# A change to a kernel

A Trainium2 kernel in raw Bass. Each change is traced through the code before it is run; then its result is given, and at the end why.

## The inputs

From the reference program:

~~~python
kernel_name = 'mk_gps_d1_gnn_r32_6f88d7'
~~~

The reference program's inputs, by name, type and shape:

~~~text
x: float32 [625, 256]
src: int32 [20625]
dst: int32 [20625]
edge_attr_64: float32 [20625, 64]
L0_gnn_Wn: float32 [3, 256, 256]
L0_gnn_bn: float32 [3, 256]
L0_gnn_We: float32 [3, 64, 256]
L0_gnn_be: float32 [3, 256]
L0_gnn_Wc: float32 [3, 512, 256]
L0_gnn_bc: float32 [3, 256]
L0_gnn_gamma: float32 [3, 256]
L0_gnn_beta: float32 [3, 256]
L0_mix_t: float32 [4]
L0_mix_w_qkv: float32 [256, 384]
L0_mix_mem_kv: float32 [2, 4, 32, 4]
L0_mix_w_out: float32 [128, 256]
L0_mix_b_out: float32 [256]
L0_mix_g_out: float32 [256]
L0_mix_g_pre: float32 [256]
L0_ffn_w1s: float32 [255, 256]
L0_ffn_b1s: float32 [255]
L0_ffn_w2s: float32 [255, 256, 256]
L0_ffn_b2s: float32 [255, 256]
~~~

## The kernel

This version passes the check below. Parts that the changes do not touch are left out, as marked.

~~~python
import numpy as np
import concourse.bass as bass
from concourse import mybir
from contextlib import ExitStack
F32 = mybir.dt.float32
BF16 = mybir.dt.bfloat16
F16 = mybir.dt.float16
I32 = mybir.dt.int32
ALU = mybir.AluOpType
ACT = mybir.ActivationFunctionType
AX = mybir.AxisListType
N = 625
D = 256
TP = 128
NT = 5
R = NT * TP
LAST = N - 4 * TP
DE = 64
EC = DE + 3
FULL = 2048
SPARE = R - N
EP = 125
EB = 2 * EP
NB = 83
EG = 6
NG = -(-NB // EG)
HR = 6
ED = 3
WX = 22
JX = WX * NT
BD = 512 // NT
E_TAIL = 6 * 512 + (N - 6 * BD) * NT
NL = 3
H, DH, MEM = 4, 32, 4
HID = H * DH
LEVELS = 8
NODES = 2 ** LEVELS - 1
LEAVES = 2 ** (LEVELS - 1)
WIN = 64
NW = 10
RING = 68
PAIRS = RING // 2
EARLY = 25
NS = 16
HEAD = 8
NLHS = 5
SUM_BANKS = (0, 1, 2, 3, 5, 6)
NSEC = 4
RU = 12
EPS_LN = 1e-5
EPS_NORM = 1e-12
SORTED = range(1, LEVELS)
ORDER = (6, 3, 1, 4, 7, 2, 5)
PLACE = {l: t for t, l in enumerate(ORDER)}
FIXED = {l: [n for n in range(2 ** l) if n < HEAD or n % 2] for l in SORTED}
MOVED = {l: 2 ** l - len(FIXED[l]) for l in SORTED}
UNITS = {l: MOVED[l] + NW - 1 for l in SORTED}
BASE = {l: sum(UNITS[m] for m in ORDER[:PLACE[l]]) for l in SORTED}
BASE2 = {l: sum(len(FIXED[m]) for m in ORDER[:PLACE[l]]) for l in SORTED}
PAIR0 = {l: sum(2 ** (m - 1) for m in ORDER[:PLACE[l]]) for l in SORTED}
U = sum(UNITS.values())
U2 = sum(len(f) for f in FIXED.values())
COLS = {l: slice(BASE[l], BASE[l] + UNITS[l]) for l in SORTED}
HALF = ((0, 512), (512, R))
LG_AT = ((5, 0), (5, NODES), (6, 0), (6, NODES), (7, 0))
B2_AT = tuple([(1, k) for k in range(2, 9)] + [(2, k) for k in range(4, 7)])
UPPER = [(l, k) for l in ORDER for k in range(UNITS[l]) if k < len(FIXED[l]) or (l, k) in B2_AT]
UP = {lk: n for n, lk in enumerate(UPPER)}
UP_FIXED = [UP[l, k] for l in ORDER for k in range(len(FIXED[l]))]
Z2_AT = ((4, 0), (7, 0), (5, 0), (4, D), (7, D))
TOP_V = (NW - 1) * WIN * 1025
TOP_PE = (RING - 1) * 4096 + (NW - 1) * D
class Chain:
    def __init__(self, eng, sem):
        self.eng, self.sem, self.n = eng, sem, 0
    def __call__(self, ins):
        ins.then_inc(self.sem, 1)
        self.n += 1
    def wait(self):
        self.eng.wait_ge(self.sem, self.n)
STEP_E = round(EB * N / ((NB - 0.5) * EB) * 2 ** 13)
SHIFT_E = 16
BASE_E = STEP_E // 2 - (WX - 1) * 2 ** 12 + SHIFT_E * 2 ** 13
def first_column(b):
    return max(0, min(N - WX, (b * STEP_E + BASE_E >> 13) - SHIFT_E))
def pieces(c0, c1, step):
    cuts = [c0] + [c for c in range(step, N, step) if c0 < c < c1] + [c1]
    return list(zip(cuts[:-1], cuts[1:]))
def rows(i):
    return TP if i < NT - 1 else LAST
def graph_layer(nc, x, src, dst, edge, Wn, bn, We, be, Wc, bc, gamma, beta, w_qkv, mem_kv, w_out, b_out, g_out,
                g_pre, w1s, b1s, w2s, b2s, out):
    ctx = ExitStack()
    with ctx:
        def sem(name):
            return ctx.enter_context(nc.semaphore(name))
        def sb(name, shape, dt=F32):
            return ctx.enter_context(nc.sbuf_tensor(name, shape, dt))
        def part(region, at, p, *dims):
            n = int(np.prod(dims))
            names = "abcd"[:len(dims)]
            flat = region[0:p, at:at + n]
            if len(dims) == 1:
                return flat
            return flat.rearrange(f"p ({' '.join(names)}) -> p {' '.join(names)}", **dict(zip(names, dims)))
        def part16(region, at, p, dt, *dims):
            n = int(np.prod(dims))
            names = "abcd"[:len(dims)]
            flat = region[0:p, at:at + n // 2].bitcast(dt)
            if len(dims) == 1:
                return flat
            return flat.rearrange(f"p ({' '.join(names)}) -> p {' '.join(names)}", **dict(zip(names, dims)))
        reg = sb("reg", [128, 25768 + 14232])
        xin = part(reg, 25768 + 12824, 128, NT, D)
        acc = sb("acc", [128, NT, D])
        vecT = sb("vecT", [128, 2, 13])
        vec_b = part(reg, 25768 + 11800, 128, 4 * D)
        gamma_b, beta_b, bout_b, gout_b = (vec_b[:, v * D:(v + 1) * D] for v in range(4))
        b1_b = sb("b1_b", [128, NODES])
        w1T = sb("w1T", [128, 2, 256])
        b2t = sb("b2t", [128, 2, D])
        w_root = sb("w_root", [128, 2, D])
        ident = sb("ident", [128, 128])
        ones = sb("ones", [128, 128])
        ones_b = sb("ones_b", [128, 128], BF16)
        zeros_b = sb("zeros_b", [128, 512], BF16)
# ... lines 127 to 134 left out
        w0_i = sb("w0_i", [NB, 2], I32)
        w0 = sb("w0", [NB, 2])
        lim = sb("lim", [NB, 2])
        tw = sb("tw", [NB, 3])
        tab_any = sb("tab_any", [1, 1], I32)
        anyf = sb("anyf", [1, 1])
        idxT = sb("idxT", [EP, 3, NB, 2])
        idxH = sb("idxH", [EP, 3, NB, 2], F16)
        baseT = sb("baseT", [EP, NB])
        stats = sb("stats", [128, NT, 6])
        mv = sb("mv", [128, NT, 2])
        rv = sb("rv", [128, 2, NT])
        rstd = sb("rstd", [128, NT])
        shares = sb("shares", [128, NT])
        epsc = sb("epsc", [128, NT])
# ... lines 150 to 166 left out
        reg_q = reg[:, 25768:]
# ... lines 168 to 196 left out
        z2_0 = part(reg_r, 21648, 128, NT, D)
        rest_0 = part(reg_r, 18576, 128, NT, D)
        parts_0 = [part16(reg_r, 23848 + 640 * q, 128, BF16, NT, D) for q in range(3)]
# ... lines 200 to 213 left out
        AT = part16(reg_q, 7680, 128, F16, NT, R)
# ... lines 215 to 220 left out
        ET = part(reg_q, 10880, 128, R)
# ... lines 222 to 226 left out
        leafb = path[:, :, LEAVES:2 * LEAVES]
        gw = part(reg_q, 2560, 128, NT, 256)
        side = part16(reg_q, 5120, 128, BF16, NT, 256, 2)
        onpath = part(reg_q, 5720, 128, NT, 256)
        xp = part16(reg_q, 7000, 128, BF16, 3, NT, D)
        Pm = part16(reg_q, 8920, 128, BF16, NT, R)
        root = part(reg_q, 10520, 128, NT, D)
        Gw = part(reg_w, 4420, NW - 1, LEAVES)
        cmp = part16(reg_w, 4550, NW - 1, BF16, 2, U)
        pre_i = reg_w[0:1, 4720:4720 + LEAVES].bitcast(I32)
        below_f = part(reg_m, 1024, 128, 128)
        sel = part16(reg_q, 13080, 3 * LEVELS, BF16, LEVELS, 128)
        first = part(reg_q, 13592, 1, U)
# ... lines 240 to 252 left out
        acc2 = part(reg_w, 2880, 128, NW * D // 2)
        second = part(reg_w, 4160, 128, NSEC, D // 2)
        os_ = part(reg_q, 7680, 128, NT, D)
        ps = ctx.enter_context(nc.psum_tensor("ps", [128, 8, 512], F32))
# ... lines 257 to 269 left out
        MADE = {n: i + 1 for i, n in enumerate((
# ... lines 271 to 280 left out
        P_ATT = {n: i + 1 for i, n in enumerate(("mkv", "kT", "kmax", "context", "sums", "qT", "values"))}
# ... lines 282 to 286 left out
        E_main, E_ready, p_c, c_ready, at_ready, at_ready_s, ET_ones, hc_ready = (sem(n) for n in (
            "E_main", "E_ready", "p_c", "c_ready", "at_ready", "at_ready_s", "ET_ones", "hc_ready"))
        AT_V = {b: n + 1 for n, b in enumerate((4, 6))}
        AT_S = {b: n + 1 for n, b in enumerate((0, 1, 2, 3, 5))}
        l_z2, l_z2e, l_y, l_r, l_sq, l_xh, l_t, l_hT = (sem(n) for n in (
            "l_z2", "l_z2e", "l_y", "l_r", "l_sq", "l_xh", "l_t", "l_hT"))
        l_hi, l_mid, l_lo = sem("l_hi"), sem("l_mid"), sem("l_lo")
        def y_of(l, i):
            return l * NT + i + 1 + l
        def hi_of(l, i):
            return 2 + (l - 1) * (NT + 1) + i
        def rest_of(l, i):
            return NT + 2 + (l - 1) * NT + i
        def mid_of(l, i):
            return 2 + (l - 1) * NT + i
        g_y, x1_ready = sem("g_y"), sem("x1_ready")
        x_cut, x_rest = sem("x_cut"), sem("x_rest")
        p_lg, v_side, s_abs, s_gw, path_ready, g_gw, p_root, s_root, g_acc = (sem(n) for n in (
            "p_lg", "v_side", "s_abs", "s_gw", "path_ready", "g_gw", "p_root", "s_root", "g_acc"))
        p_cnt, v_cnt, p_pre, v_pre, p_rk, v_rank, v_Pm, p_gwT, s_gwT = (sem(n) for n in (
            "p_cnt", "v_cnt", "p_pre", "v_pre", "p_rk", "v_rank", "v_Pm", "p_gwT", "s_gwT"))
        colp_ready, tabs_u, pool_tabs, below_ready = (sem(n) for n in ("colp_ready", "tabs_u", "pool_tabs", "below_ready"))
        TABS = {n: i + 1 for i, n in enumerate(("steps", "nodes", "addresses"))}
        p_sort, s_sort, p_rows, s_rows, p_spread, spread_read = (sem(n) for n in (
            "p_sort", "s_sort", "p_rows", "s_rows", "p_spread", "spread_read"))
# ... lines 312 to 314 left out
        def loads_of(p):
            return (in_ring[p % NS], 16 * (p // NS + 1))
        def level_of(p):
            return [l for l in ORDER if PAIR0[l] <= p][-1]
        def last_step(p):
            l = level_of(p)
            if MOVED[l] == 0:
                return BASE[l] + UNITS[l]
            return BASE[l] + max(p - PAIR0[l] + 6, HEAD + 1)
        def blocks(g):
            return range(g * EG, min((g + 1) * EG, NB))
        def registers(ap, engine, top):
            _, values = nc.values_load_multi_w_load_instructions(
                ap, engines=[engine], min_val=0, max_val=top,
                skip_runtime_bounds_check_because="tables of columns that are clamped where they are made")
            return values
        def within(value, top):
            return nc.s_assert_within(value, 0, top,
                                      skip_runtime_bounds_check_because="fields of packed tables, clamped where they are made")
        block = ctx.enter_context(nc.Block())
        def edge_group(e, g):
            to, sem_ = raw[:, g % ED, :].rearrange("p (b c) -> p b c", b=EG), in_ed[g % ED]
            n = len(blocks(g)) - (g == NG - 1)
            frm = edge[g * EG * EB:(g * EG + n) * EB, :].rearrange("(b p c) f -> p b (c f)", p=EP, c=2)
            e.dma_start(to[0:112, 0:n, :], frm[0:112]).then_inc(sem_, 16)
            e.dma_start(to[112:EP, 0:n, :], frm[112:EP]).then_inc(sem_, 16)
            if g == NG - 1:
                last = edge[(NB - 1) * EB:(NB - 1) * EB + EP, :]
                e.dma_start(to[0:63, n, 0:DE], last[0:EP:2]).then_inc(sem_, 16)
                e.dma_start(to[63:EP, n, 0:DE], last[1:EP:2]).then_inc(sem_, 16)
        def groups_to(d):
            return max(b for b in range(NB) if first_column(b) < d) // EG + 1
        def bank_full(e, b):
            if b < 5:
                e.wait_ge(edge_done, groups_to((b + 1) * BD))
            else:
                e.wait_ge(edges_end, 1)
        def raw_loaded(g):
            return (in_ed[g % ED], 32 * (g // ED + 1) + (32 if g == NG - 1 else 0))
        def at_bank(b):
            d0, d1 = b * BD, min((b + 1) * BD, N)
            return (AT[:, :, d0:d1].rearrange("p t d -> p d t"),
                    ps[:, b, 0:(d1 - d0) * NT].rearrange("p (d t) -> p d t", t=NT))
        @block.sync
        def _(e):
            for i in (1, 3):
                e.dma_start(xin[:, i, :], x[i * TP:(i + 1) * TP, :]).then_inc(in_x[i], 16)
            e.dma_start(vrow[12:13, :], g_pre.unsqueeze(0)).then_inc(in_vec, 16)
            for r, v in enumerate((bn, be, gamma, beta)):
                e.dma_start(vrow[3 * r:3 * r + 3, :], v).then_inc(in_vec, 16)
# ... lines 365 to 368 left out
            for j, v in ends:
                e.dma_start(idxi[80:NB - 1, j, :], v[80 * EB:(NB - 1) * EB].rearrange("(g e) -> g e", e=EB)
                            ).then_inc(in_idx, 16)
                for h in range(2):
                    cut = (NB - 1) * EB
                    e.dma_start(idxi[NB - 1:NB, j, h * EP:(h + 1) * EP], v[cut:cut + EP].unsqueeze(0)).then_inc(in_idx, 16)
            for l in range(NL):
                e.dma_start(wn[:, :, l, :], Wn[l].rearrange("(k p) d -> p k d", p=128)).then_inc(in_wn[l], 16)
                e.dma_start(wc[:, :, l, :], Wc[l].rearrange("(k p) d -> p k d", p=128)).then_inc(in_wc[l], 16)
                if l == 0:
                    e.wait_ge(made, MADE["rhs"])
                    e.dma_start(rhs_aug[EC - 1:EC, :, :], bc.unsqueeze(0)).then_inc(in_bc, 16)
                    e.dma_start(mkv[:, :, :], mem_kv.rearrange("s h d m -> (h d) s m")).then_inc(in_mkv, 16)
            for g in range(NL):
# ... lines 383 to 400 left out
            def pair(p):
                l = level_of(p)
                n0 = 2 ** l - 1 + 2 * (p - PAIR0[l])
                e.dma_start(ring[:, p % PAIRS, :].rearrange("p (n c) -> p n c", n=2),
                            w2s[n0:n0 + 2].rearrange("n (p k) d -> p n (k d)", p=128)
                            ).then_inc(in_ring[p % NS], 16)
            e.wait_ge(edges_end, 1)
            e.wait_ge(s_w1T, 1)
            for p in range((NODES - 1) // 2):
                if p == 23:
                    e.wait_ge(l_y, NT)
                if p == EARLY:
                    e.wait_ge(v_rank, 1)
                    e.wait_ge(x_rest, 4)
                    e.wait_ge(g_gw, 1)
                    e.wait_ge(s_root, NT)
                if p == EARLY + 5:
                    e.wait_ge(colp_ready, 1)
# ... lines 419 to 427 left out
            e.wait_ge(added, UP[B2_AT[-1]] + 1)
            e.dma_start(out[0:4 * TP, :].rearrange("(t p) d -> p t d", p=TP), acc[:, 0:NT - 1, :]).then_inc(s_acc, 16)
            e.dma_start(out[4 * TP:4 * TP + 112, :], acc[0:112, NT - 1, :]).then_inc(s_acc, 16)
            e.dma_start(out[4 * TP + 112:N, :], acc[112:LAST, NT - 1, :]).then_inc(s_acc, 16)
            e.wait_ge(s_acc, 48)
            e.wait_ge(s_out, 16 * NT)
        @block.gpsimd
        def _(e):
# ... lines 436 to 440 left out
            e.affine_select(out=ident[:, :], in_=ident[:, :], compare_op=ALU.not_equal, fill=1.0, base=0,
                            pattern=[[-1, 128]], channel_multiplier=1).then_inc(made, 1)
            e.memset(zeros_b[:, :], 0.0).then_inc(made, 1)
            e.memset(ones[:, :], 1.0).then_inc(made, 1)
            c(e.memset(lhs_e, 0.0))
# ... lines 446 to 495 left out
            e.wait_ge(ET_ones, 1)
            e.memset(AT[:, :, N:R], 0.0).then_inc(ET_ones, 1)
            e.wait_ge(acc_ready, 1)
            e.wait_ge(hc_ready, NT)
# ... lines 500 to 531 left out
            for q, parts in enumerate((slice(0, NT - 1), slice(NT - 1, NT))):
                e.wait_ge(x_cut, q + 1)
                e.tensor_tensor(rest[:, parts, :], xf[:, parts, :], xp[:, 0, parts, :], ALU.subtract).then_inc(x_rest, 1)
            e.wait_ge(path_ready, 1)
            for q, parts in enumerate((slice(0, NT - 1), slice(NT - 1, NT))):
                e.wait_ge(x_cut, q + 3)
                e.wait_ge(x_rest, q + 1)
                e.tensor_tensor(xp[:, 2, parts, :], rest[:, parts, :], xp[:, 1, parts, :], ALU.subtract).then_inc(x_rest, 1)
            e.wait_ge(s_gw, 1)
            e.tensor_tensor(onpath[:, :, 0:NODES], gw[:, :, 0:NODES], path[:, :, 1:NODES + 1], ALU.mult).then_inc(g_gw, 1)
            e.wait_ge(v_Pm, NT)
            for i in range(NT):
                e.wait_ge(s_root, i + 1)
                e.tensor_tensor(acc[:, i, :], acc[:, i, :], root[:, i, :], ALU.add).then_inc(g_acc, 1)
            c(e.memset(acc2, 0.0))
            e.wait_ge(tabs_u, TABS["addresses"])
            c.wait()
            for n, (l, k) in enumerate(UPPER):
                u = BASE[l] + k
                if k < len(FIXED[l]) and k % RU == 0:
                    offs = registers(tab_v[0:1, u:u + min(RU, len(FIXED[l]) - k)], mybir.EngineType.Pool, TOP_V)
                e.wait_ge(cleared, n + 1)
                if n >= 1:
                    e.wait_ge(added, n)
                if k < len(FIXED[l]):
                    to = acc2[:, bass.ds(within(offs[k % RU] >> 10, (NW - 1) * WIN) * (D // 2 // WIN), D // 2)]
                    e.tensor_tensor(to, to, second[:, (BASE2[l] + k) % NSEC, :], ALU.add).then_inc(added, 1)
                else:
                    i, half = divmod(B2_AT.index((l, k)), 2)
                    to = acc[half * WIN:(half + 1) * WIN, i, :]
                    e.tensor_tensor(to, to, consts[half * WIN:(half + 1) * WIN, :], ALU.add).then_inc(added, 1)
            e.wait_ge(tokens, 1)
            e.wait_ge(s_acc, 48)
            for j in range(NT):
                e.wait_ge(os_ready, 4 * (j // 2 + 1))
# ... lines 567 to 569 left out
        def _(e):
# ... lines 571 to 576 left out
            def features(g):
                if g == 0:
                    e.wait_ge(made, MADE["er_ones"])
                e.wait_ge(*raw_loaded(g))
                n = 2 * len(blocks(g)) - (g == NG - 1)
                e.copy(er[:, 2 * g * EG:2 * g * EG + n, 0:DE],
                       raw[:, g % ED, 0:n * DE].rearrange("p (n f) -> p n f", f=DE)).then_inc(er_ready, 1)
            def wn_T(l):
                e.wait_ge(p_wnT, l + 1)
                e.copy(WnT[:, l % 2, :, :], ps[:, 5, :].rearrange("p (f k) -> p f k", f=2)).then_inc(s_wnT, 1)
            def raug(l):
                e.wait_ge(p_raug, l + 1)
                e.copy(rhs_aug[0:66, l, :], ps[0:66, 6, 0:D]).then_inc(s_raug, 1)
            def w12(l):
                for k in range(2):
                    e.wait_ge(p_w12, 2 * l + k + 1)
                    e.copy(W12[:, k, l, :], ps[:, 4 + 3 * k, :]).then_inc(s_w12, 1)
            def z2_first(i):
                e.wait_ge(l_z2, i + 1)
                e.copy(z2_0[:, i, :], ps[:, Z2_AT[i][0], Z2_AT[i][1]:Z2_AT[i][1] + D]).then_inc(l_z2e, 1)
            e.wait_ge(made, MADE["ones"])
            c(e.activation(small[:, 0:1], ones[:, 0:1], ACT.Sqrt))
# ... lines 599 to 603 left out
            def token_T(i):
                e.wait_ge(p_xnT, i + 1)
                e.copy(hT[:, :, i * TP:(i + 1) * TP],
                       ps[:, 2 + i % 2, 0:2 * TP].rearrange("p (k t) -> p k t", k=2)).then_inc(s_hT, 1)
            def attend(i):
                e.wait_ge(p_qkv, i + 1)
                e.activation(qkv[:, i, :], ps[:, i % 2, 0:3 * HID], ACT.Copy,
                             scale=small[:, 24 + i:25 + i]).then_inc(s_qkv, 1)
# ... lines 612 to 629 left out
            e.wait_ge(tabs_e, 1)
            e.copy(baseT[:, :], ps[0:EP, 3, 2 * NB:3 * NB]).then_inc(idx_S, 1)
            features(0)
            w12(0)
# ... lines 634 to 648 left out
            e.wait_ge(p_w1T, 1)
            e.copy(w1T[:, :, 0:NODES], ps[:, 5, :].rearrange("p (k n) -> p k n", k=2)[:, :, 0:NODES]).then_inc(s_w1T, 1)
            e.wait_ge(p_att, P_ATT["qT"])
            c(e.copy(qT[:, 0:4 * TP], ps[:, 3, :]))
            e.copy(qT[:, 4 * TP:], ps[:, 6, 0:TP]).then_inc(s_qT, 1)
            for i in range(3):
                z2_first(i)
            features(4)
            for i in range(3, NT):
                z2_first(i)
            for i in range(NT):
                e.wait_ge(v_mo, i + 1)
                e.activation(sq[:, i, :], acc[:, i, :], ACT.Square,
                             accum_out=small[:, 1300 + i:1301 + i]).then_inc(s_sq, 1)
            e.wait_ge(s_sq, NT)
            e.activation(small[:, 1300:1300 + NT], small[:, 1300:1300 + NT], ACT.Sqrt).then_inc(s_sq, 1)
            e.copy(parts_0[0], z2_0).then_inc(l_hi, 1)
            def at_part(b):
                at_to, at_frm = at_bank(b)
                bank_full(e, b)
                e.copy(at_to, at_frm).then_inc(at_ready_s, 1)
            for g in range(5, NG):
                features(g)
                if g == 7:
                    e.wait_ge(l_z2e, NT + 1)
                    e.copy(parts_0[1], rest_0).then_inc(l_mid, 1)
                if g == 10:
                    at_part(0)
                if g == 12:
                    at_part(1)
            at_part(2)
            at_part(3)
# ... lines 681 to 683 left out
            def c_part(n):
                c0, c1 = HALF[n]
                e.wait_ge(p_c, n + 1)
                e.copy(c_row[:, c0:c1], ps[:, 7, 0:c1 - c0]).then_inc(c_ready, 1)
# ... lines 688 to 690 left out
            for l in range(NL):
                if l > 0:
                    def z2_mid(i):
                        e.wait_ge(l_z2e, rest_of(l, i))
                        e.copy(z2[1][:, i, :], z2_rest[:, i % 3, :]).then_inc(l_mid, 1)
                    for i in range(NT):
                        e.wait_ge(l_z2, l * NT + i + 1)
                        e.copy(z2[0][:, i, :], ps[:, i, 0:D]).then_inc(l_hi, 1)
                        if i >= 1:
                            z2_mid(i - 1)
                    z2_mid(NT - 1)
                    e.wait_ge(l_y, y_of(l, -1))
                    e.copy(rhs_aug[96:128, l, :], ps[96:128, NT - 1, 0:D]).then_inc(l_hi, 1)
                def relu(i):
                    e.wait_ge(l_t, l * NT + i + 1)
                    for k in range(2):
                        ins = e.activation(hT[:, k, i * TP:(i + 1) * TP], ps[:, 5 + i % 3, k * TP:(k + 1) * TP], ACT.Relu,
                                           bias=vecT[:, k, 9 + l:10 + l], scale=vecT[:, k, 6 + l:7 + l])
                        if k == 0:
                            c(ins)
                        else:
                            ins.then_inc(l_hT, 1)
# ... lines 713 to 720 left out
            def cut(q, n, frm):
                i0, i1 = (0, NT - 1, NT)[n:n + 2]
                e.copy(xp[:, q, i0:i1, :], frm[:, i0:i1, :]).then_inc(x_cut, 1)
            e.wait_ge(l_r, NL * NT + 1)
            e.activation(rstd[:, 0:NT - 1], rv[:, 1, 0:NT - 1], ACT.Sqrt).then_inc(l_sq, 1)
            def x_T(i):
                e.wait_ge(p_xnT, NT + i + 1)
                e.copy(hT[:, :, i * TP:(i + 1) * TP],
                       ps[:, i, 0:2 * TP].rearrange("p (k t) -> p k t", k=2)).then_inc(s_hT, 1)
# ... lines 730 to 744 left out
            cut(1, 1, rest)
            e.wait_ge(v_side, 2)
            c(e.activation(gw[:, 0:4, 0:NODES].rearrange("p (b t) n -> p b t n", b=2), lg_pairs, ACT.Abs))
            e.activation(gw[:, 4, 0:NODES], ps[:, 7, 0:NODES], ACT.Abs).then_inc(s_abs, 1)
            c.wait()
            e.wait_ge(s_abs, 1)
            e.activation(gw[:, :, 0:NODES], gw[:, :, 0:NODES], ACT.Gelu).then_inc(s_gw, 1)
            e.wait_ge(s_gw, 1)
            e.wait_ge(p_root, 1)
            for i in range(NT):
                e.activation(root[:, i, :], ps[:, i, D:2 * D], ACT.Copy, scale=gw[:, i, 0:1]).then_inc(s_root, 1)
            def sorted_tokens(m):
                k, (c0, c1) = m // 2, HALF[m % 2]
                e.wait_ge(p_sort, m + 1)
                e.copy(xsT[:, k, c0:c1], ps[:, m, 0:c1 - c0]).then_inc(s_sort, 1)
            sorted_tokens(0)
            sorted_tokens(1)
            e.wait_ge(p_rows, 1)
# ... lines 763 to 765 left out
                e.wait_ge(p_spread, n + 1)
                e.copy(nleaf[:, c0:c1], ps[:, (4, 7)[n], 0:c1 - c0]).then_inc(spread_read, 1)
            sorted_tokens(2)
            sorted_tokens(3)
            e.wait_ge(p_tok, 1)
            e.copy(tokp[:, :, :].rearrange("p t q -> p (t q)"), ps[:, 4, 0:2 * NT]).then_inc(s_tok, 1)
            e.wait_ge(g_acc, NT)
            for i in range(NT):
                e.wait_ge(p_gwT, i + 1)
                c(e.copy(gwT[:, 0, i * TP:(i + 1) * TP], ps[:, (7, 2)[i % 2], 0:TP]))
                e.copy(gwT[0:127, 1, i * TP:(i + 1) * TP], ps[0:127, (7, 2)[i % 2], TP:2 * TP]).then_inc(s_gwT, 1)
            for n, (l, k) in enumerate(UPPER):
                e.wait_ge(used2, n + 1)
# ... lines 779 to 791 left out
        def _(e):
# ... lines 793 to 807 left out
            def normal(i):
                e.tensor_scalar(acc[:, i, :], xin[:, i, :], mv[:, i, 0:1], rstd[:, i:i + 1], ALU.subtract,
                                ALU.mult).then_inc(xn_ready, 1)
# ... lines 811 to 854 left out
            e.wait_ge(xn_ready, NT)
            e.tensor_tensor(xin[:, :, :], xin[:, :, :], acc[:, :, :], ALU.add).then_inc(v_xx, 1)
            e.wait_ge(p_idx, 1)
            e.tensor_copy(idxH[:, :, :, :].rearrange("p j b q -> p j q b"),
# ... lines 859 to 861 left out
            e.tensor_copy(tab_any[:, :], anyf[:, :]).then_inc(tabs_e, 1)
            def edge_hots(g):
                if g == 0:
                    e.wait_ge(idx_T, 1)
                    e.wait_ge(made, MADE["iota"])
                if g >= HR:
                    e.wait_ge(edge_done, g - HR + 1)
                b, n = g * EG, len(blocks(g))
                s0 = g % HR * EG
                def pairs(to, w, j):
                    e_keys = idxH[:, j, b:b + n, :].unsqueeze(2).broadcast_to([EP, n, w, 2])
                    return e.tensor_tensor(to, iota2[0:EP, 0:w, :].unsqueeze(1).broadcast_to([EP, n, w, 2]), e_keys,
                                           ALU.is_equal)
                pairs(jhot[:, s0:s0 + n, :, :], JX, 1)
                keys = idxH[:, 2, b:b + n, :].rearrange("p b q -> p (b q)")
                e.tensor_tensor(dhot[:, 2 * s0:2 * (s0 + n), :], iota[0:EP, 0:WX].unsqueeze(1).broadcast_to([EP, 2 * n, WX]),
                                keys.unsqueeze(2).broadcast_to([EP, 2 * n, WX]), ALU.is_equal)
                ins = pairs(bhot[:, s0:s0 + n, :, :], 128, 0)
                ins.then_inc(hots, 1)
# ... lines 881 to 901 left out
            c.wait()
            e.tensor_tensor(qv, qv, qb, ALU.subtract).then_inc(v_sub, 1)
            e.wait_ge(p_att, P_ATT["kmax"])
            e.wait_ge(v_mkv, 1)
            e.tensor_tensor(small[0:MEM, 200:200 + HID], mkvT[:, 0, :], ps[0:MEM, 3, 384:384 + HID],
                            ALU.subtract).then_inc(v_sub, 1)
            Ek = qkv[:, :, HID:2 * HID]
            e.tensor_tensor(Ek, Ek, ps[:, 3, 384:384 + HID].unsqueeze(1).broadcast_to([128, NT, HID]),
                            ALU.subtract).then_inc(v_sub, 1)
            edge_hots(2)
            e.wait_ge(s_exp, 1)
# ... lines 913 to 927 left out
            e.wait_ge(v_xx, 1)
            for i in range(NT):
                e.wait_ge(p_mo, i + 1)
                e.tensor_tensor(acc[:, i, :], ps[:, i % 2, 0:D], bout_b[:, :], ALU.add).then_inc(v_mo, 1)
            for g in range(5, HR):
                edge_hots(g)
            ss2 = small[:, 1300:1300 + NT]
            e.wait_ge(s_sq, NT + 1)
            c(e.tensor_scalar(ss2, ss2, EPS_NORM, float(1.0 / np.sqrt(D)), ALU.max, ALU.mult))
            c.wait()
            c(e.reciprocal(ss2, ss2))
            c.wait()
            for i in range(NT):
                c(e.scalar_tensor_tensor(out=acc[:, i, :], in0=acc[:, i, :], scalar=ss2[:, i:i + 1], in1=gout_b[:, :],
                                         op0=ALU.mult, op1=ALU.mult))
            c.wait()
            e.tensor_tensor(acc[:, :, :], acc[:, :, :], xin[:, :, :], ALU.add).then_inc(acc_ready, 1)
            for g in range(HR, NG):
                edge_hots(g)
                if g == HR:
                    e.wait_ge(l_hi, 1)
                    e.tensor_tensor(rest_0, z2_0, parts_0[0], ALU.subtract).then_inc(l_z2e, 1)
                if g == HR + 2:
                    e.wait_ge(l_mid, 1)
                    e.tensor_tensor(parts_0[2], rest_0, parts_0[1], ALU.subtract).then_inc(l_lo, 1)
            def at_part(b):
                at_to, at_frm = at_bank(b)
                bank_full(e, b)
                e.tensor_copy(at_to, at_frm).then_inc(at_ready, 1)
            e.wait_ge(s_sq, NT)
            at_part(4)
            (again,) = registers(tab_any[0:1, 0:1], mybir.EngineType.DVE, 1)
            with e.If(again > 0):
                e.wait_ge(edge_done, NG)
                w = Chain(e, w_keys)
                e.wait_ge(idx_S, 1)
# ... lines 964 to 1024 left out
                w.wait()
                e.tensor_copy(AT[:, :, N:R], picks[:, :, 128 - SPARE:128]).then_inc(w_hot, 1)
                e.wait_ge(edges_end, 1)
                w(e.tensor_copy(ET[96:128, 0:512], ps[96:128, 0, :]))
# ... lines 1029 to 1040 left out
            def times_share(i):
                tile = slice(i * TP, (i + 1) * TP)
                e.tensor_tensor(hTc[:, :, tile], hT[:, :, tile], c_row[:, tile].unsqueeze(1).broadcast_to([128, 2, TP]),
                                ALU.mult).then_inc(hc_ready, 1)
# ... lines 1045 to 1069 left out
            def tile_end(i):
                e.wait_ge(g_y, i + 1)
                e.scalar_tensor_tensor(out=acc[:, i, :], in0=y[:, i, :], scalar=0.0, in1=acc[:, i, :], op0=ALU.max,
                                       op1=ALU.add).then_inc(x1_ready, 1)
                e.wait_ge(x1_ready, i + 1)
                c(e.bn_stats(stats[:, i, :], acc[:, i, :]))
            def z2_less(l, i):
                if i >= 3:
                    e.wait_ge(l_lo, mid_of(l, i - 3))
                e.wait_ge(l_hi, hi_of(l, i))
                e.tensor_tensor(z2_rest[:, i % 3, :], ps[:, i, 0:D], z2[0][:, i, :], ALU.subtract).then_inc(l_z2e, 1)
            def z2_low(l, i):
                e.wait_ge(l_mid, mid_of(l, i))
                e.tensor_tensor(z2[2][:, i, :], z2_rest[:, i % 3, :], z2[1][:, i, :], ALU.subtract).then_inc(l_lo, 1)
            for l in range(NL - 1):
# ... lines 1085 to 1091 left out
            def norm_end(i0, i1):
                c.wait()
                for i in range(i0, i1):
                    c(e.bn_aggr(mv[:, i, :], stats[:, i, :]))
                c.wait()
                c(e.tensor_scalar(rv[:, 0, i0:i1], mv[:, i0:i1, 1], EPS_LN, None, ALU.add))
                c.wait()
                e.reciprocal(rv[:, 1, i0:i1], rv[:, 0, i0:i1]).then_inc(l_r, 1)
                e.wait_ge(l_sq, NL * NT + (1 if i0 == 0 else 2))
                for i in range(i0, i1):
                    e.tensor_scalar(xf[:, i, :], acc[:, i, :], mv[:, i, 0:1], rstd[:, i:i + 1], ALU.subtract,
                                    ALU.mult).then_inc(xn_ready, 1)
# ... lines 1104 to 1207 left out
            def level_rows(t, n):
                c0, c1 = HALF[n]
                if n == 0:
                    if t > 1:
                        e.wait_ge(lhs_full, BASE[ORDER[t - 1]])
                        e.wait_ge(lhs2_full, BASE2[ORDER[t - 1]])
                    c(e.tensor_scalar(nrow[:, t % 2 * R:(t % 2 + 1) * R], nleaf, LEVELS - 1 - ORDER[t], None,
                                      ALU.logical_shift_right))
                e.wait_ge(p_spread, 2 * t + n + 3)
                e.tensor_tensor(xs[t % 2][:, :, c0:c1], xsT[:, :, c0:c1],
                                ps[:, 5 + n if t == 0 else 7, 0:c1 - c0].unsqueeze(1).broadcast_to([128, 2, c1 - c0]),
                                ALU.mult).then_inc(spread_read, 1)
            def masked(to, t, off, node):
                nodes = nrow[:, t % 2 * R:(t % 2 + 1) * R]
                return e.scalar_tensor_tensor(out=to, in0=nodes[:, bass.ds(off, WIN)].unsqueeze(1).broadcast_to([128, 2, WIN]),
                                              scalar=node, in1=xs[t % 2][:, :, bass.ds(off, WIN)], op0=ALU.is_equal,
                                              op1=ALU.mult)
# ... lines 1225 to 1264 left out
        def _(e):
            def mm(to, lhsT, rhs, start, stop):
                return e.matmul(to, lhsT, rhs, start=start, stop=stop, skip_group_check=True)
            def tr(to, frm, k):
                return e.transpose(to, frm, ident[0:k, 0:k])
            def keep_busy(bank, n):
                for _ in range(n):
                    mm(ps[:, bank, :], zeros_b[:, 0:128], zeros_b[:, :], False, False)
# ... lines 1273 to 1275 left out
            def wn_T(l):
                e.wait_ge(in_wn[l], 16)
                if l > 0:
                    e.wait_ge(s_wnT, l)
                for f in range(2):
                    for k in range(2):
                        ins = tr(ps[:, 5, f * 256 + k * 128:f * 256 + (k + 1) * 128], wn[:, k, l, f * 128:(f + 1) * 128], 128)
                ins.then_inc(p_wnT, 1)
# ... lines 1284 to 1296 left out
            def w12(l):
                e.wait_ge(s_wnT, l + 1)
                for k in range(2):
                    if l == 0:
                        e.wait_ge(s_we, 1)
                    else:
                        e.wait_ge(s_w12, 2 * l + k - 1)
                    for half in range(2):
                        for f in range(2):
                            ins = mm(ps[:, 4 + 3 * k, half * D:(half + 1) * D], WnT[:, l % 2, f, k * 128:(k + 1) * 128],
                                     wc[:, 2 * half + f, l, :], f == 0, f == 1)
                    ins.then_inc(p_w12, 1)
            def token_T(i):
                e.wait_ge(xn_ready, i + 1)
                if i >= 2:
                    e.wait_ge(s_hT, i - 1)
                for k in range(2):
                    ins = tr(ps[:, 2 + i % 2, k * TP:(k + 1) * TP], acc[:, i, k * 128:(k + 1) * 128], 128)
                ins.then_inc(p_xnT, 1)
            def attend(i):
                e.wait_ge(s_hT, i + 1)
                if i >= 2:
                    e.wait_ge(s_qkv, i - 1)
                for k in range(2):
                    ins = mm(ps[:, i % 2, 0:3 * HID], hT[:, k, i * TP:(i + 1) * TP], wq[:, k, :], k == 0, k == 1)
                ins.then_inc(p_qkv, 1)
# ... lines 1323 to 1391 left out
            def z2_first(i):
                b, o = Z2_AT[i]
                if i >= 3:
                    e.wait_ge(l_z2e, i - 2)
                for k in range(2):
                    ins = mm(ps[:, b, o:o + D], hT[:, k, i * TP:(i + 1) * TP], W12[:, k, 0, D:2 * D], k == 0, k == 1)
                ins.then_inc(l_z2, 1)
# ... lines 1399 to 1408 left out
            for i in range(3, NT):
                z2_first(i)
            e.wait_ge(made, MADE["zeros_b"])
            for b in (2, 3, 6, 5, 4, 7, 1, 0):
                if b in (5, 4, 7):
                    e.wait_ge(l_z2e, {5: 3, 4: 4, 7: 5}[b])
                if b < 2:
                    e.wait_ge(v_mo, NT - b)
# ... lines 1417 to 1433 left out
            with e.If(again > 0):
# ... lines 1435 to 1452 left out
                for t in range(NT):
                    mm(ps[:, 0, :], picks[:, t, :], over[:, t, 0:512], t == 0, t == NT - 1)
                    mm(ps[:, 1, 0:N - 512], picks[:, t, :], over[:, t, 512:N], t == 0, t == NT - 1)
                    mm(ps[:, 2, 0:D], picks[:, t, :], z2_0[:, t, :], t == 0, t == NT - 1)
            mm(ps_flat[:, 511:512], zeros_b[:, 0:128], zeros_b[:, 0:1], False, False).then_inc(edges_end, 1)
            def h_w2(l, tiles):
                for i in tiles:
                    e.wait_ge(l_hT, (l - 1) * NT + i + 1)
                    for k in range(2):
                        ins = mm(ps[:, i, 0:D], hT[:, k, i * TP:(i + 1) * TP], W12[:, k, l, D:2 * D], k == 0, k == 1)
                    ins.then_inc(l_z2, 1)
            def own(l, i):
                e.wait_ge(hc_ready, l * NT + i + 1)
                for k in range(2):
                    mm(ps[:, i, 0:D], hTc[:, k, i * TP:(i + 1) * TP], W12[:, k, l, 0:D], l > 0 and i < NT - 1 and k == 0,
                       False)
            def sums(l, i):
                return mm(ps[:, i, 0:D], ET[:, i * TP:(i + 1) * TP], rhs_aug[:, l, :], False, True)
            def around(l, i):
                for j in range(NT):
                    for q in range(3):
                        ins = mm(ps[:, i, 0:D], AT[:, j, i * TP:(i + 1) * TP], (z2 if l else parts_0)[q][:, j, :],
                                 (l == 0 or i == NT - 1) and j == q == 0, False)
                return ins
            def back(l, i):
                e.wait_ge(l_xh, l * NT + i + 1)
                if i >= 3:
                    e.wait_ge(l_hT, l * NT + i - 2)
                for k in range(2):
                    ins = tr(ps[:, 5 + i % 3, k * TP:(k + 1) * TP], xhat[:, i, k * 128:(k + 1) * 128], 128)
                ins.then_inc(l_t, 1)
            def share_row(n):
                c0, c1 = HALF[n]
                return mm(ps[:, 7, 0:c1 - c0], row65[DE:DE + 2, 0:1].broadcast_to([2, 128]), ET[DE:DE + 2, c0:c1], True, True)
# ... lines 1487 to 1489 left out
            e.wait_ge(at_ready_s, AT_S[1])
            e.wait_ge(l_lo, 1)
            around(0, 0)
            e.wait_ge(c_ready, 1)
# ... lines 1494 to 1498 left out
            for i in range(1, NT + 1):
                if i < NT:
                    e.wait_ge(at_ready_s, AT_S[(2, 3, 5, 5)[i - 1]])
                    if i >= 3:
                        e.wait_ge(at_ready, AT_V[(4, 6)[i - 3]])
                    around(0, i)
                own(0, i - 1)
                sums(0, i - 1).then_inc(l_y, 1)
                if i >= 2:
                    back(0, i - 2)
            h_w2(1, range(3))
            back(0, NT - 1)
            for l in range(1, NL):
                h_w2(l, range(3, NT))
                for i in range(NT - 1):
                    e.wait_ge(l_z2e, rest_of(l, i))
                    own(l, i)
                e.wait_ge(l_lo, mid_of(l, NT - 1))
                around(l, NT - 1).then_inc(l_y, 1)
                for i in range(NT):
                    if i < NT - 1:
                        around(l, i)
                    if i in (0, NT - 1):
                        e.wait_ge(l_hi, hi_of(l, NT))
                    if i == NT - 1:
                        own(l, i)
                    sums(l, i).then_inc(l_y, 1)
                    if i >= 2 and l < NL - 1:
                        back(l, i - 2)
                if l < NL - 1:
                    back(l, NT - 2)
                    h_w2(l + 1, range(3))
                    back(l, NT - 1)
            e.wait_ge(in_late, 112)
            for b, n in ((5, 2), (6, 2), (7, 1)):
                mm(ps[:, b, 0:n * NODES].rearrange("p (t n) -> p t n", t=n), ones[0:1, :],
                   b1_b[0:1, :].unsqueeze(1).broadcast_to([1, n, NODES]), True, False)
            keep_busy(7, 12)
            def x_T(i):
                e.wait_ge(xn_ready, NT + i + 1)
                for k in range(2):
                    ins = tr(ps[:, i, k * TP:(k + 1) * TP], xf[:, i, k * 128:(k + 1) * 128], 128)
                ins.then_inc(p_xnT, 1)
            def logits(i):
                b, o = LG_AT[i]
                e.wait_ge(s_hT, NT + i + 1)
                for k in range(2):
                    ins = mm(ps[:, b, o:o + NODES], hT[:, k, i * TP:(i + 1) * TP], w1T[:, k, 0:NODES], False, k == 1)
                ins.then_inc(p_lg, 1)
            x_T(0)
            x_T(1)
# ... lines 1550 to 1560 left out
            keep_busy(4, 8)
            mm(ps[:, 4, 0:D], zeros_b[:, 0:128], zeros_b[:, 0:D], False, False).then_inc(p_root, 1)
            e.wait_ge(made, MADE["zeros_b"])
            e.wait_ge(s_abs, 1)
            keep_busy(7, 2)
            e.wait_ge(path_ready, 1)
            for i in range(NT):
                ins = mm(ps[:, 7, 0:1], leafb[:, i, :], ones_b[:, 0:1], i == 0, i == NT - 1)
# ... lines 1569 to 1584 left out
            def sort_tokens(k, i):
                e.wait_ge(v_Pm, i + 1)
                for q in range(3):
                    for n, (c0, c1) in enumerate(HALF):
                        ins = mm(ps[:, 2 * k + n, 0:c1 - c0], xp[:, q, i, k::2], Pm[:, i, c0:c1],
                                 q == 0 and i == 0, q == 2 and i == NT - 1)
                if i == NT - 1:
                    ins.then_inc(p_sort, 2)
            e.wait_ge(s_root, NT)
            keep_busy(3, 8)
            e.wait_ge(x_rest, 4)
# ... lines 1596 to 1604 left out
            def spread(t, n):
                c0, c1 = HALF[n]
                if t > 0:
                    e.wait_ge(spread_read, 2 * t + n + 2)
                if t == 1:
                    e.wait_ge(s_gwT, NT)
                mm(ps[:, (4, 7)[n] if t < 0 else 5 + n if t == 0 else 7, 0:c1 - c0], sel[:, ORDER[t] if t >= 0 else 0, :],
                   leaf_rows[:, c0:c1], True, True).then_inc(p_spread, 1)
# ... lines 1613 to 1630 left out
            ins.then_inc(p_tok, 1)
            e.wait_ge(g_gw, 1)
            e.wait_ge(s_sort, 3)
            for i in range(NT):
# ... lines 1635 to 1689 left out
_INS = ["x", "src", "dst", "edge_attr_64", "L0_gnn_Wn", "L0_gnn_bn", "L0_gnn_We", "L0_gnn_be", "L0_gnn_Wc", "L0_gnn_bc",
        "L0_gnn_gamma", "L0_gnn_beta", "L0_mix_w_qkv", "L0_mix_mem_kv", "L0_mix_w_out", "L0_mix_b_out",
        "L0_mix_g_out", "L0_mix_g_pre", "L0_ffn_w1s", "L0_ffn_b1s", "L0_ffn_w2s", "L0_ffn_b2s"]
def kernel(**inputs):
# ... lines 1694 to 1699 left out
    for name in _INS:
        a = _np.ascontiguousarray(inputs[name])
        arrays[f"in_{name}_dram"] = a
        args.append(nc.dram_tensor(f"in_{name}_dram", a.shape, _mybir.dt.from_np(a.dtype), kind="ExternalInput").ap())
    out = nc.dram_tensor("out_0_dram", (N, D), F32, kind="ExternalOutput").ap()
# ... lines 1705 to 1708 left out
~~~

## The check

Each version is built for the chip and then run in the instruction-level simulator with its race detector on. The run must end, and the outputs must be finite and agree with the reference within bounds. A version can fail by a data race, a semaphore race, a deadlock, NaN or inf, wrong values, a read of memory that it has not written, or a refusal by the build. The simulator fills memory that was never written with NaN and refuses most reads of bytes that still belong to an earlier tile. The race detector takes semaphore waits and drains, with what follows from them, as order. Queue order serves between TensorE's matmuls and transposes, except in the row-tile case below; on another engine it does not order a compute instruction's write after an earlier compute instruction's read, whatever the distance. It also counts as data races, when nothing orders them, two engines on one PSUM bank and 32-partition quadrant, reads included; two matmuls from different row tiles of one tiling mode into one bank and quadrant; and two Pool instructions in which different Q7 cores both read or both write the same 16 partitions, the cores being counted from each operand's start partition. A wait on an engine's compute instruction covers its earlier compute instructions. Most reads of SBUF or PSUM bytes last written under another tensor's name are refused, padding included.

## Change 1, to the kernel above

~~~diff
--- before.py
+++ after.py
@@ -117,7 +117,9 @@
         vec_b = part(reg, 25768 + 11800, 128, 4 * D)
         gamma_b, beta_b, bout_b, gout_b = (vec_b[:, v * D:(v + 1) * D] for v in range(4))
         b1_b = sb("b1_b", [128, NODES])
-        w1T = sb("w1T", [128, 2, 256])
+        spare = sb("spare", [128, 1342])
+        w1T = part(spare, 830, 128, 2, 256)
+        root = part(spare, 0, 128, NT, D)
         b2t = sb("b2t", [128, 2, D])
         w_root = sb("w_root", [128, 2, D])
         ident = sb("ident", [128, 128])
@@ -138,9 +140,9 @@
         tw = sb("tw", [NB, 3])
         tab_any = sb("tab_any", [1, 1], I32)
         anyf = sb("anyf", [1, 1])
-        idxT = sb("idxT", [EP, 3, NB, 2])
-        idxH = sb("idxH", [EP, 3, NB, 2], F16)
-        baseT = sb("baseT", [EP, NB])
+        idxT = part(spare, 0, EP, 3, NB, 2)
+        idxH = part16(spare, 498, EP, F16, 3, NB, 2)
+        baseT = part(spare, 747, EP, NB)
         stats = sb("stats", [128, NT, 6])
         mv = sb("mv", [128, NT, 2])
         rv = sb("rv", [128, 2, NT])
@@ -230,7 +232,6 @@
         onpath = part(reg_q, 5720, 128, NT, 256)
         xp = part16(reg_q, 7000, 128, BF16, 3, NT, D)
         Pm = part16(reg_q, 8920, 128, BF16, NT, R)
-        root = part(reg_q, 10520, 128, NT, D)
         Gw = part(reg_w, 4420, NW - 1, LEAVES)
         cmp = part16(reg_w, 4550, NW - 1, BF16, 2, U)
         pre_i = reg_w[0:1, 4720:4720 + LEAVES].bitcast(I32)
@@ -290,19 +291,19 @@
         AT_S = {b: n + 1 for n, b in enumerate((0, 1, 2, 3, 5))}
         l_z2, l_z2e, l_y, l_r, l_sq, l_xh, l_t, l_hT = (sem(n) for n in (
             "l_z2", "l_z2e", "l_y", "l_r", "l_sq", "l_xh", "l_t", "l_hT"))
-        l_hi, l_mid, l_lo = sem("l_hi"), sem("l_mid"), sem("l_lo")
+        l_hi, l_mid, l_lo, rest_ready = sem("l_hi"), sem("l_mid"), sem("l_lo"), sem("rest_ready")
         def y_of(l, i):
             return l * NT + i + 1 + l
         def hi_of(l, i):
-            return 2 + (l - 1) * (NT + 1) + i
+            return 3 + (l - 1) * (NT + 1) + i
         def rest_of(l, i):
-            return NT + 2 + (l - 1) * NT + i
+            return NT + 1 + (l - 1) * NT + i
         def mid_of(l, i):
             return 2 + (l - 1) * NT + i
         g_y, x1_ready = sem("g_y"), sem("x1_ready")
         x_cut, x_rest = sem("x_cut"), sem("x_rest")
-        p_lg, v_side, s_abs, s_gw, path_ready, g_gw, p_root, s_root, g_acc = (sem(n) for n in (
-            "p_lg", "v_side", "s_abs", "s_gw", "path_ready", "g_gw", "p_root", "s_root", "g_acc"))
+        p_lg, v_side, s_abs, s_gw, path_ready, g_gw, p_root, s_root = (sem(n) for n in (
+            "p_lg", "v_side", "s_abs", "s_gw", "path_ready", "g_gw", "p_root", "s_root"))
         p_cnt, v_cnt, p_pre, v_pre, p_rk, v_rank, v_Pm, p_gwT, s_gwT = (sem(n) for n in (
             "p_cnt", "v_cnt", "p_pre", "v_pre", "p_rk", "v_rank", "v_Pm", "p_gwT", "s_gwT"))
         colp_ready, tabs_u, pool_tabs, below_ready = (sem(n) for n in ("colp_ready", "tabs_u", "pool_tabs", "below_ready"))
@@ -353,8 +354,8 @@
             return (in_ed[g % ED], 32 * (g // ED + 1) + (32 if g == NG - 1 else 0))
         def at_bank(b):
             d0, d1 = b * BD, min((b + 1) * BD, N)
-            return (AT[:, :, d0:d1].rearrange("p t d -> p d t"),
-                    ps[:, b, 0:(d1 - d0) * NT].rearrange("p (d t) -> p d t", t=NT))
+            return (AT[:, :, d0:d1],
+                    ps[:, b, 0:(d1 - d0) * NT].rearrange("p (d t) -> p t d", t=NT))
         @block.sync
         def _(e):
             for i in (1, 3):
@@ -539,15 +540,13 @@
                 e.tensor_tensor(xp[:, 2, parts, :], rest[:, parts, :], xp[:, 1, parts, :], ALU.subtract).then_inc(x_rest, 1)
             e.wait_ge(s_gw, 1)
             e.tensor_tensor(onpath[:, :, 0:NODES], gw[:, :, 0:NODES], path[:, :, 1:NODES + 1], ALU.mult).then_inc(g_gw, 1)
-            e.wait_ge(v_Pm, NT)
-            for i in range(NT):
-                e.wait_ge(s_root, i + 1)
-                e.tensor_tensor(acc[:, i, :], acc[:, i, :], root[:, i, :], ALU.add).then_inc(g_acc, 1)
-            c(e.memset(acc2, 0.0))
+            e.wait_ge(s_root, NT + 1)
             e.wait_ge(tabs_u, TABS["addresses"])
             c.wait()
             for n, (l, k) in enumerate(UPPER):
                 u = BASE[l] + k
+                if n % 8 == 4 and n < 8 * NT:
+                    c(e.tensor_tensor(acc[:, n // 8, :], acc[:, n // 8, :], root[:, n // 8, :], ALU.add))
                 if k < len(FIXED[l]) and k % RU == 0:
                     offs = registers(tab_v[0:1, u:u + min(RU, len(FIXED[l]) - k)], mybir.EngineType.Pool, TOP_V)
                 e.wait_ge(cleared, n + 1)
@@ -557,6 +556,7 @@
                     to = acc2[:, bass.ds(within(offs[k % RU] >> 10, (NW - 1) * WIN) * (D // 2 // WIN), D // 2)]
                     e.tensor_tensor(to, to, second[:, (BASE2[l] + k) % NSEC, :], ALU.add).then_inc(added, 1)
                 else:
+                    c.wait()
                     i, half = divmod(B2_AT.index((l, k)), 2)
                     to = acc[half * WIN:(half + 1) * WIN, i, :]
                     e.tensor_tensor(to, to, consts[half * WIN:(half + 1) * WIN, :], ALU.add).then_inc(added, 1)
@@ -654,24 +654,26 @@
             for i in range(3):
                 z2_first(i)
             features(4)
+            e.wait_ge(l_z2e, 3)
+            e.copy(parts_0[0][:, 0:3, :], z2_0[:, 0:3, :]).then_inc(l_hi, 1)
             for i in range(3, NT):
                 z2_first(i)
+            e.wait_ge(l_z2e, NT)
+            e.copy(parts_0[0][:, 3:NT, :], z2_0[:, 3:NT, :]).then_inc(l_hi, 1)
             for i in range(NT):
                 e.wait_ge(v_mo, i + 1)
                 e.activation(sq[:, i, :], acc[:, i, :], ACT.Square,
                              accum_out=small[:, 1300 + i:1301 + i]).then_inc(s_sq, 1)
             e.wait_ge(s_sq, NT)
             e.activation(small[:, 1300:1300 + NT], small[:, 1300:1300 + NT], ACT.Sqrt).then_inc(s_sq, 1)
-            e.copy(parts_0[0], z2_0).then_inc(l_hi, 1)
             def at_part(b):
                 at_to, at_frm = at_bank(b)
                 bank_full(e, b)
                 e.copy(at_to, at_frm).then_inc(at_ready_s, 1)
+            e.wait_ge(rest_ready, 2)
+            e.copy(parts_0[1], rest_0).then_inc(l_mid, 1)
             for g in range(5, NG):
                 features(g)
-                if g == 7:
-                    e.wait_ge(l_z2e, NT + 1)
-                    e.copy(parts_0[1], rest_0).then_inc(l_mid, 1)
                 if g == 10:
                     at_part(0)
                 if g == 12:
@@ -753,6 +755,8 @@
             e.wait_ge(p_root, 1)
             for i in range(NT):
                 e.activation(root[:, i, :], ps[:, i, D:2 * D], ACT.Copy, scale=gw[:, i, 0:1]).then_inc(s_root, 1)
+            e.copy(acc2.rearrange("p (t d) -> p t d", t=NT), zeros_b[:, 0:D].unsqueeze(1).broadcast_to([128, NT, D])
+                   ).then_inc(s_root, 1)
             def sorted_tokens(m):
                 k, (c0, c1) = m // 2, HALF[m % 2]
                 e.wait_ge(p_sort, m + 1)
@@ -769,7 +773,6 @@
             sorted_tokens(3)
             e.wait_ge(p_tok, 1)
             e.copy(tokp[:, :, :].rearrange("p t q -> p (t q)"), ps[:, 4, 0:2 * NT]).then_inc(s_tok, 1)
-            e.wait_ge(g_acc, NT)
             for i in range(NT):
                 e.wait_ge(p_gwT, i + 1)
                 c(e.copy(gwT[:, 0, i * TP:(i + 1) * TP], ps[:, (7, 2)[i % 2], 0:TP]))
@@ -931,6 +934,15 @@
                 e.tensor_tensor(acc[:, i, :], ps[:, i % 2, 0:D], bout_b[:, :], ALU.add).then_inc(v_mo, 1)
             for g in range(5, HR):
                 edge_hots(g)
+            for n, tiles in enumerate((slice(0, 3), slice(3, NT))):
+                e.wait_ge(l_hi, n + 1)
+                e.tensor_tensor(rest_0[:, tiles, :], z2_0[:, tiles, :], parts_0[0][:, tiles, :],
+                                ALU.subtract).then_inc(rest_ready, 1)
+            for g in range(HR, NG):
+                edge_hots(g)
+                if g == HR + 1:
+                    e.wait_ge(l_mid, 1)
+                    e.tensor_tensor(parts_0[2], rest_0, parts_0[1], ALU.subtract).then_inc(l_lo, 1)
             ss2 = small[:, 1300:1300 + NT]
             e.wait_ge(s_sq, NT + 1)
             c(e.tensor_scalar(ss2, ss2, EPS_NORM, float(1.0 / np.sqrt(D)), ALU.max, ALU.mult))
@@ -942,14 +954,6 @@
                                          op0=ALU.mult, op1=ALU.mult))
             c.wait()
             e.tensor_tensor(acc[:, :, :], acc[:, :, :], xin[:, :, :], ALU.add).then_inc(acc_ready, 1)
-            for g in range(HR, NG):
-                edge_hots(g)
-                if g == HR:
-                    e.wait_ge(l_hi, 1)
-                    e.tensor_tensor(rest_0, z2_0, parts_0[0], ALU.subtract).then_inc(l_z2e, 1)
-                if g == HR + 2:
-                    e.wait_ge(l_mid, 1)
-                    e.tensor_tensor(parts_0[2], rest_0, parts_0[1], ALU.subtract).then_inc(l_lo, 1)
             def at_part(b):
                 at_to, at_frm = at_bank(b)
                 bank_full(e, b)
@@ -1504,9 +1508,12 @@
                     around(0, i)
                 own(0, i - 1)
                 sums(0, i - 1).then_inc(l_y, 1)
-                if i >= 2:
+                if 2 <= i < NT:
                     back(0, i - 2)
-            h_w2(1, range(3))
+                if i == NT:
+                    h_w2(1, range(1))
+                    back(0, NT - 2)
+            h_w2(1, range(1, 3))
             back(0, NT - 1)
             for l in range(1, NL):
                 h_w2(l, range(3, NT))
@@ -1526,8 +1533,9 @@
                     if i >= 2 and l < NL - 1:
                         back(l, i - 2)
                 if l < NL - 1:
+                    h_w2(l + 1, range(1))
                     back(l, NT - 2)
-                    h_w2(l + 1, range(3))
+                    h_w2(l + 1, range(1, 3))
                     back(l, NT - 1)
             e.wait_ge(in_late, 112)
             for b, n in ((5, 2), (6, 2), (7, 1)):
~~~

### Trace

1. The hunks in order.
- `spare` [128, 1342] is new. It holds `w1T` at 830, `root` at 0, `idxT` at 0, `idxH` at 498 and `baseT` at 747. The old tensors go, and `root` leaves reg_q 10520.
- `rest_ready` is new. `hi_of` starts at 3, `rest_of` at NT+1, and `g_acc` is removed.
- `at_bank` swaps the loop order of both views.
- Pool: the root adds move into the UPPER loop, and the `v_Pm` wait and the `acc2` memset go. The B2 branch gains `c.wait()`.
- ACT: `parts_0[0]` is cut in two and earlier. `parts_0[1]` comes before features(5). `acc2` is zeroed after root, and the `g_acc` wait goes.
- DVE: rest_0, hots 6..13 and `parts_0[2]` come before the `ss2` work.
- PE: `h_w2(l+1, 0)` is issued before `back(l, NT-2)`.

2. Space and fields of `spare`. idxT takes 3·83·2 = 498 words, 0..498. idxH takes 249 words, 498..747. baseT takes 83, 747..830. w1T takes 512, 830..1342. The removed tensors held 2048 + 1992 + 996 + 332 = 5368 bytes, and the new one holds 1342·4 = 5368 bytes. There is no growth, and all starts are aligned.

3. Does `root` (0..1280) destroy live data? It covers idxT, idxH, baseT and w1T words 830..1280. w1T is read by `logits` through `w1T[:, k, 0:NODES]`. ACT writes root after `e.wait_ge(p_root, 1)`. It has by then read the logits from banks 5..7 in the Abs instructions, and `v_side` ≥ 2 places it behind DVE work far past the edge code. idxT and idxH are read by `edge_hots` and the `again` block, both earlier on DVE. These reads close. All bytes carry the name `spare`, so no name conflict arises.

4. Counts at layer 0. l_hi now gets 2 increments, and `hi_of(1,0)` = 3 is the first z2 copy. `hi_of(1,NT)` = 8 is 2 + 5 copies + rhs_aug. For l=2, `hi_of(2,0)` = 9 follows. l_z2e gets NT = 5 and `rest_of(1,0)` = 6 is the first z2_less; `rest_of(2,4)` = 15 = 5+5+5. l_mid and l_lo still get one each in layer 0. The counts agree. Any wait on l_z2e or l_hi in the omitted lines cannot be seen.

5. Data of the split cut. ACT waits l_z2e ≥ 3 and copies tiles 0..2, then waits 5 and copies 3..4. DVE waits l_hi n+1 and subtracts the same tiles, giving rest_ready 1 and 2. ACT waits 2 before `parts_0[1]`. DVE waits l_mid 1 before `parts_0[2]`, which also covers its own rest_0 writes. PE still waits `l_lo, 1`. All RAW edges are closed.

6. Can the new order deadlock? DVE waits l_hi 2 after edge_hots(5). ACT needs `z2_first(4)` for it, which PE issues before the bank clears. ACT Squares need v_mo, all made earlier on DVE. `rest_ready` 2 is made before hots(6). edge_hots(13) waits edge_done ≥ 8, so it needs features 0..7. ACT reaches features 5..7 after l_mid, which needs only rest_ready. at_part(0) at g=10 needs `groups_to(102)`: the column is about 7.576b − 6.7, b ≤ 14, so 3 groups. at_part(1) needs b ≤ 27, so 5 groups. No printed edge wait needs acc_ready. No cycle is found.

7. Do the early writes of parts_0[0] (reg_r 23848..24488) and rest_0 (18576..19856) hit live attention buffers or `sq`? rest_0 is written after all v_mo but no longer after s_sq, and parts_0[0] possibly before v_mo. The places of `sq`, `qT`, `qkv` and others are left out. This stays open. z2_0 in the same region is already written at this time, which says nothing firm of the other ranges.

8. `ss2` work after hots: `s_sq` ≥ NT+1 is still awaited, and `acc_ready` follows. The Pool consumer waits acc_ready 1. This only comes later.

9. `at_bank`: (d t) viewed as p t d against AT[:, t, d]. Both sides are [128, 5, 102], and bank 6 gives 13·5 = 65 elements. Each element has the same source and target as before. VectorE and ScalarE may read PSUM strided, so it is legal.

10. PE order. `h_w2(1, range(1))` waits l_hT ≥ 1. `back(0, 3)` waits l_hT ≥ 0·5+3−2 = 1, the same value. For l=1 both wait 6. So the moved matmul adds no new wait that could block. Bank 0 was read for y before relu(0), which l_hT covers. The ACT z2 copies of the next layer follow all relus in its queue, and they wait l_z2, issued after the last `around`. The Trainium skill states that MATMULs start and complete in program order, so z2 is not overwritten under a reader. Closed.

11. Pool adds. UPPER begins with 36 entries of level 6, 8 of level 3, then 2 fixed of level 1, so the first B2 entry is n = 46. Root adds fall at n = 4, 12, 20, 28, 36, five tiles, all before 46. Each `c(...)` counts, and `c.wait()` in the B2 branch covers them. The B2 operands starting at partition 64 are served by other cores, and this wait orders them against the full adds. The output DMA waits `added` past the last B2, which follows. `s_root` ≥ NT+1 covers root and acc2. Readers of old acc, such as the xf normalisation, precede x_T, the logits and then p_root. Closed.

12. ACT zeroing: `zeros_b[:, 0:D]` broadcast to [128, 5, 256] = 1280 words, and acc2 is NW·D/2 = 1280. The shape is legal, and zeros_b was made before `ones`, for which ACT waited. A bf16 zero converts to 0. Is reg_w 2880..4160 free then? The memset used to stand behind `v_Pm, NT`; now only p_root and s_abs-side waits precede it. Printed neighbours are `second` 4160, `Gw` 4420, `cmp` 4550 and `pre_i` 4720, all outside. Other users of 2880..4160 are in omitted lines, so no conflict can be shown.

13. Removed `g_acc` before gwT. ACT waits p_gwT, and PE waits g_gw and s_sort 3 before the transposes. s_sort 3 needs p_sort from `sort_tokens`, which needs v_Pm NT. So the DVE part of the old order remains. If gwT lies on the old root place, root is no longer there. gwT's place is unseen, but no printed reader is in conflict.

14. Weighing. Every printed count, shape and wait closes. The riskiest new accesses are the ACT zeroing of acc2 without v_Pm and the earlier parts_0/rest_0 writes, whose neighbours are hidden. The consumer side is closed by `e.wait_ge(s_root, NT + 1)` and `e.wait_ge(rest_ready, 2)`. The forecast is a pass. If it fails, a data race on an aliased region is the likeliest form.

Verdict before the run: it passes the check (chance of passing: 70 in 100).

### Result

The version passed the check. It also gave the right result on a Trainium2 chip.

## Why change 1 passed

A near version failed with a semaphore race:

~~~text
SemaphoreRace: PE (I-9792) waits for semaphore $203 l_z2e >= 4, which can be met by DVE (I-4029) (incremented it to 4) and also by Activation (I-3040) (incremented it to 5): on hardware the wait may pass after either.
~~~

From that version to this one (the hunks that bear on the fault; 8 others are left out):

~~~diff
--- before.py
+++ after.py
@@ -291,5 +292,5 @@
         l_z2, l_z2e, l_y, l_r, l_sq, l_xh, l_t, l_hT = (sem(n) for n in (
             "l_z2", "l_z2e", "l_y", "l_r", "l_sq", "l_xh", "l_t", "l_hT"))
-        l_hi, l_mid, l_lo = sem("l_hi"), sem("l_mid"), sem("l_lo")
+        l_hi, l_mid, l_lo, rest_ready = sem("l_hi"), sem("l_mid"), sem("l_lo"), sem("rest_ready")
         def y_of(l, i):
             return l * NT + i + 1 + l
@@ -297,11 +298,11 @@
             return 3 + (l - 1) * (NT + 1) + i
         def rest_of(l, i):
-            return NT + 3 + (l - 1) * NT + i
+            return NT + 1 + (l - 1) * NT + i
         def mid_of(l, i):
             return 2 + (l - 1) * NT + i
         g_y, x1_ready = sem("g_y"), sem("x1_ready")
         x_cut, x_rest = sem("x_cut"), sem("x_rest")
-        p_lg, v_side, s_abs, s_gw, path_ready, g_gw, p_root, s_root, g_acc = (sem(n) for n in (
-            "p_lg", "v_side", "s_abs", "s_gw", "path_ready", "g_gw", "p_root", "s_root", "g_acc"))
+        p_lg, v_side, s_abs, s_gw, path_ready, g_gw, p_root, s_root = (sem(n) for n in (
+            "p_lg", "v_side", "s_abs", "s_gw", "path_ready", "g_gw", "p_root", "s_root"))
         p_cnt, v_cnt, p_pre, v_pre, p_rk, v_rank, v_Pm, p_gwT, s_gwT = (sem(n) for n in (
             "p_cnt", "v_cnt", "p_pre", "v_pre", "p_rk", "v_rank", "v_Pm", "p_gwT", "s_gwT"))
@@ -671,5 +671,5 @@
                 bank_full(e, b)
                 e.copy(at_to, at_frm).then_inc(at_ready_s, 1)
-            e.wait_ge(l_z2e, NT + 2)
+            e.wait_ge(rest_ready, 2)
             e.copy(parts_0[1], rest_0).then_inc(l_mid, 1)
             for g in range(5, NG):
@@ -937,16 +938,5 @@
                 e.wait_ge(l_hi, n + 1)
                 e.tensor_tensor(rest_0[:, tiles, :], z2_0[:, tiles, :], parts_0[0][:, tiles, :],
-                                ALU.subtract).then_inc(l_z2e, 1)
-            ss2 = small[:, 1300:1300 + NT]
-            e.wait_ge(s_sq, NT + 1)
-            c(e.tensor_scalar(ss2, ss2, EPS_NORM, float(1.0 / np.sqrt(D)), ALU.max, ALU.mult))
-            c.wait()
-            c(e.reciprocal(ss2, ss2))
-            c.wait()
-            for i in range(NT):
-                c(e.scalar_tensor_tensor(out=acc[:, i, :], in0=acc[:, i, :], scalar=ss2[:, i:i + 1], in1=gout_b[:, :],
-                                         op0=ALU.mult, op1=ALU.mult))
-            c.wait()
-            e.tensor_tensor(acc[:, :, :], acc[:, :, :], xin[:, :, :], ALU.add).then_inc(acc_ready, 1)
+                                ALU.subtract).then_inc(rest_ready, 1)
             for g in range(HR, NG):
                 edge_hots(g)
~~~

The weakest place is the pair of early `rest_0` subtractions on DVE. The first waits only for `l_hi` 1, so it can run while ACT is still copying tiles 3 and 4 of layer 0; the second waits for `l_hi` 2, which follows those copies. PE clears banks 4 and 7 behind `e.wait_ge(l_z2e, {5: 3, 4: 4, 7: 5}[b])`, so value 4 must mean that ACT has read tile 3, which `Z2_AT` puts in bank 4.

In the near version the subtractions incremented `l_z2e`. After `l_hi` reached 1, DVE's increment could be the fourth, ahead of `z2_first(3)`. The message reports exactly this: the wait `l_z2e >= 4` can be met by DVE, while ACT makes 5. The PE wait is likely the bank 4 clear; the message does not print its line.

Here DVE uses `.then_inc(rest_ready, 1)` and ACT waits `e.wait_ge(rest_ready, 2)` before `parts_0[1]`. In the printed lines the first five `l_z2e` increments are then all ACT's. `rest_of` drops to `NT + 1 + ...`, giving 6 for layer 1's first `z2_less`, which itself waits `l_hi` 3.

The kernel before the change also counted `rest_0` on `l_z2e`, but behind `l_hi` 1, then incremented only after all five copies. The rule behind the message, where each increment is 1 as on `l_z2e`: an increment that a wait does not count must be ordered after the wait or after the increments that it counts.

The trace in hindsight. The forecast was right. Steps 4 and 5 decided it: 5, 6 and 15 recount correctly for `l_z2e`, and `rest_ready` carries both subtractions. Neither asks who can make values 3, 4 and 5 at PE's bank clears, the risk that the near version met, so the real reason is only partly reached. Steps 7 and 12 left region overlaps open, and steps 3, 10 and 13 lean partly on left-out lines (the logits view, the read of y, gwT's place). The pass settles these doubts for the simulator's check, and the chip run gave the right result, though neither shows the hidden addresses.

To carry over. When a producer is split or moved earlier, list for every wait on its semaphore which engines can supply each value. If a second engine's increment that the wait does not count can now overtake the first one's increments, matching totals do not make the wait safe.
